# Linear attention with layer norm and a routed mixture-of-experts feed-forward

A Trainium2 kernel in raw Bass, and a series of changes to it. Each change is traced through the code, then its result is given.

The first phase, `block_a`, walks the batches in pairs with buffers indexed by `u`. PE forms the products, the Scalar engine does the softmax exponentials and normalization, the Vector engine does maxima, statistics and routing, Pool does the norm factors and scatters slot entries, and SP loads inputs and stores `x1_sb` and `alone`. The second phase, `block_b`, runs each expert in blocks of 256 slots, and Pool, PE, the Scalar engine and the Vector engine read the number of blocks from `plan`. Pool gathers rows by index, PE multiplies with weights split into high and low parts, the Scalar engine applies GELU, the Vector engine sums and normalizes into `y`, and Pool puts the rows out by index. Counting semaphores order all of this, including dependencies between instructions of one engine.

## The inputs

The reference program's inputs, by name, type and shape:

~~~text
L0_attn_x: float32 [16, 1024, 256]
L0_attn_Wq: float32 [256, 256]
L0_attn_Wk: float32 [256, 256]
L0_attn_Wv: float32 [256, 256]
L0_attn_Wo: float32 [256, 256]
L0_attn_bo: float32 [256]
L0_ffn_wr: float32 [8, 256]
L0_ffn_w1: float32 [8, 256, 1024]
L0_ffn_b1: float32 [8, 1024]
L0_ffn_w2: float32 [8, 1024, 256]
L0_ffn_b2: float32 [8, 256]
~~~

## The kernel

This version passes the check below. Parts that the changes do not touch are left out, as marked.

~~~python
import numpy as np
import concourse.bass as bass
from concourse import mybir
from contextlib import ExitStack
def build(nc, x, x_t, wq, wk, wv_t, wo, wo_t, bo, bo_t, wr_t, w1, b1_t, w2, b2, out):
    F = mybir.dt.float32
    R = mybir.dt.float32r
    I = mybir.dt.int32
    ALU = mybir.AluOpType
    ACT = mybir.ActivationFunctionType
    X = mybir.AxisListType.X
    NB, N, D = x.shape
    E, _, FF = w1.shape
    P = 128
    T = NB * N
    TILES = N // P
    PAIRS = TILES // 2
    DK = D // P
    FT = FF // P
    CAP = max(8, int(T * 2 // E * 1.25))
    SLOTS = E * CAP
    TCOLS = SLOTS // P
    BLK = 256
    UNITS = 4
    BT = BLK // P
    BLOCKS = CAP // BLK
    HEADS = 16
    CTX_SCALE = 1.0 / float(np.sqrt(D // HEADS)) / D
    EPS = 1e-5
    DROPPED = float(2 ** 23)
# ... lines 31 to 33 left out
    x1_dram = nc.dram_tensor("x1_rows", (T + BLK, D), F, kind="Internal").ap()
    EW = 4
    table_dram = nc.dram_tensor("slot_table", (SLOTS, EW), I, kind="Internal").ap()
# ... lines 37 to 41 left out
    with outer:
        def sem(name):
            return outer.enter_context(nc.semaphore(name))
        def sems(name, n):
            return [sem(f"{name}{i}") for i in range(n)]
        apart = sem("apart")
        def wait_apart(eng, which, value):
            eng.wait_ge(which, value)
            eng.sem_inc(apart, 1)
        def keep(name, shape, dt=F):
            return outer.enter_context(nc.sbuf_tensor(name, shape, dt))
# ... lines 53 to 62 left out
        def load_expert(sp, e):
            sp.dma_start(w_raw[:, 0:W1].rearrange("p (k f) -> p k f", k=DK),
                         w1[e, :, :].rearrange("(k p) f -> p k f", p=P)).then_inc(w_loaded, 16)
            sp.dma_start(w_raw[:, W1:2 * W1].rearrange("p (k d) -> p k d", k=FT),
                         w2[e, :, :].rearrange("(k p) d -> p k d", p=P)).then_inc(w_loaded, 16)
        with ExitStack() as phase:
            def sb(name, shape, dt=F):
                return phase.enter_context(nc.sbuf_tensor(name, shape, dt))
            def ps(name, shape):
                return phase.enter_context(nc.psum_tensor(name, shape, F))
            DX = D + E
# ... lines 74 to 185 left out
                def load_xt(b):
                    sp.dma_start(xt_raw[:, :].rearrange("p (k n) -> p k n", k=DK), xt_rows[b]).then_inc(xt_loaded, 16)
                def load_x(b, u):
                    sp.dma_start(x_raw[u][:, :, 0:D], x_rows[b].rearrange("p (t d) -> p t d", d=D)).then_inc(x_loaded[u], 16)
                def column_chunks(w):
                    return w.rearrange("(k p) d -> p k d", p=P)
# ... lines 192 to 214 left out
                def store_alone(b):
                    sp.wait_ge(alone_done, b + 1)
                    sp.dma_start(out_store[b], alone[:, :, :].rearrange("p t d -> p (t d)")).then_inc(alone_stored, 16)
                def body(pair, u, x_left=True, xt_left=True):
                    b = pair * 2 + u
                    if x_left:
                        sp.wait_ge(r_done, (b + 1) * TILES)
                        load_x(b + 2, u)
                    if not (isinstance(pair, int) and pair == 0 and u == 0):
                        store_alone(b - 1)
                    if xt_left:
                        sp.wait_ge(xt_lo_done, b + 4)
                        load_xt(b + 4)
                    sp.wait_ge(x1_done, b + 1)
                    sp.dma_start(x1_store[b].rearrange("p (t d) -> p t d", d=D), x1_sb[u][:, :, 0:D]).then_inc(x1_stored[u], 16)
# ... lines 230 to 245 left out
            def _(pool):
                count = [0]
                def made(ins):
                    count[0] += 1
                    ins.then_inc(const_step, 1)
                    pool.wait_ge(const_step, count[0])
# ... lines 252 to 284 left out
                def norm_again(b, u):
                    if not (isinstance(b, int) and b < 2):
                        pool.wait_ge(alone_done, b - 1)
                    nc.gpsimd.tensor_tensor(again[u][:, :], mean_var[:, :, 1], rstd[:, :], ALU.mult).then_inc(again_step, 1)
                    pool.wait_ge(again_step, 3 * b + 1)
                    nc.gpsimd.tensor_tensor(again[u][:, :], again[u][:, :], rstd[:, :], ALU.mult).then_inc(again_step, 1)
                    wait_apart(pool, again_step, 3 * b + 2)
                    nc.gpsimd.tensor_scalar(again[u][:, :], again[u][:, :], EPS, None, ALU.add).then_inc(again_step, 1)
                    pool.wait_ge(again_step, 3 * b + 3)
                    nc.gpsimd.tensor_tensor(again[u][:, :], again[u][:, :], minus_half[:, :], ALU.pow).then_inc(again_done, 1)
                def scatter(b, u):
                    wait_apart(pool, slots_ready, b + 1)
                    for t in range(TILES):
                        for c in range(2):
                            pool.indirect_dma_start(
                                out=table_dram, out_offset=bass.IndirectOffsetOnAxis(ap=where[u][:, c, t:t + 1], axis=0),
                                in_=entry[u][:, c, t, :], in_offset=None,
                                bounds_check=SLOTS - 1, oob_is_err=False).then_inc(entries_written[u], 16)
                pool.wait_ge(pads_stored, 16 * (1 + BT))
                def body(pair, u, first, last):
                    b = pair * 2 + u
                    if not first:
                        norm_chain(b - 1)
                        norm_again(b - 1, 1 - u)
                        scatter(b - 1, 1 - u)
# ... lines 310 to 316 left out
            def _(act):
                def split_xt_hi(b, u, first=False):
                    act.wait_ge(xt_loaded, 16 * (b + 1))
                    if not first:
                        act.wait_ge(k_ready, PAIRS * (b - 1))
                    nc.scalar.activation(xt_hi[u], xt_raw[:, :], ACT.Copy).then_inc(xt_hi_done, 1)
                def k_softmax(b, u, o):
                    act.wait_ge(k_max_done, DK * b + o + 1)
                    nc.scalar.activation(k_exp[:, o, :], k_ps[:, :], ACT.Exp, bias=nk_max[:, u, o:o + 1],
                                         accum_out=zk[:, u, o:o + 1]).then_inc(k_exp_done, 1)
                def q_softmax(b, u, j, x_free=None):
                    act.wait_ge(q_max_done, PAIRS * b + j + 1)
                    for t in (2 * j, 2 * j + 1):
                        nc.scalar.activation(q_exp[u][:, t, :], q_ps[:, t % 2, 0:D], ACT.Exp,
                                             bias=nq_max[:, u, t:t + 1], accum_out=zq[:, u, t:t + 1]).then_inc(q_exp_done, 1)
                    if x_free is not None:
                        act.wait_ge(r_done, x_free)
                    nc.scalar.activation(x_raw[u][:, 2 * j:2 * j + 2, D:DX], q_ps[:, :, D:DX], ACT.Copy).then_inc(lx_done, 1)
                def normalize(b, u, half):
                    if half == 0:
                        act.wait_ge(norm_ready, b + 1)
                    for t in range(half * TILES // 2, (half + 1) * TILES // 2):
                        ins = nc.scalar.activation(x1_sb[u][:, t, 0:D], x1_sb[u][:, t, 0:D], ACT.Identity,
                                                   bias=nshift[:, t:t + 1], scale=rstd[:, t:t + 1])
                    if half:
                        ins.then_inc(x1_done, 1)
                def renormalize(b, u):
                    act.wait_ge(again_done, b + 1)
                    if not (isinstance(b, int) and b == 0):
                        act.wait_ge(alone_stored, 16 * b)
                    for t in range(TILES):
                        ins = nc.scalar.activation(alone[:, t, :], x1_sb[u][:, t, 0:D], ACT.Copy, scale=again[u][:, t:t + 1])
                    ins.then_inc(alone_done, 1)
                def gate_exp(b):
                    act.wait_ge(gap_ready, b + 1)
                    nc.scalar.activation(gap_exp[:, :], gap[:, :], ACT.Exp).then_inc(gap_exp_done, 1)
                split_xt_hi(0, 0, True)
                for j in range(PAIRS):
                    if j == 1:
                        split_xt_hi(1, 1, True)
                    if j % 2 == 1:
                        k_softmax(0, 0, j // 2)
                    q_softmax(0, 0, j)
                def split_weights_hi(half):
                    if half == 0:
                        act.wait_ge(w_loaded, 32)
                        act.wait_ge(k_ready, PAIRS * NB)
                    nc.scalar.activation(w_hi[0][:, half * W1:(half + 1) * W1], w_raw[:, half * W1:(half + 1) * W1],
                                         ACT.Copy).then_inc(w_hi_done, 1)
                def body(pair, u, first, last):
                    b = pair * 2 + u
                    more = not last
                    split_next = not (isinstance(pair, int) and pair == NB // 2 - 1)
                    def kt_out(j):
                        act.wait_ge(kt_ready, PAIRS * b + j + 1)
                        if j >= 2:
                            act.wait_ge(kt_used, PAIRS * b + j - 1)
                        elif not first:
                            act.wait_ge(kt_used, PAIRS * b)
                        nc.scalar.activation(kt[:, j % 2, :], t_ps[:, j % 2, :], ACT.Copy).then_inc(kt_done, 1)
                    def qt(j):
                        act.wait_ge(qt_ready, PAIRS * b + j + 1)
                        if j >= 2:
                            act.wait_ge(o_ready, TILES * b + 2 * j - 2)
                        elif not first:
                            act.wait_ge(o_ready, TILES * b - 2 + 2 * j)
                        nc.scalar.activation(qt_hi[:, j % 2, :], t_ps[:, j % 2, :], ACT.Copy).then_inc(qt_hi_done, 1)
                    kt_out(0)
                    kt_out(1)
                    if more:
                        q_softmax(b + 1, 1 - u, 0, None if first else TILES * b)
                    if last:
                        split_weights_hi(0)
                    kt_out(2)
                    if last:
                        split_weights_hi(1)
                    if split_next:
                        split_xt_hi(b + 2, u)
                    kt_out(3)
                    if more:
                        q_softmax(b + 1, 1 - u, 1)
                    if not first and not (isinstance(b, int) and b == 1):
                        renormalize(b - 2, u)
                    if not first:
                        gate_exp(b - 1)
                    act.wait_ge(kt_used, PAIRS * (b + 1))
                    if not first:
                        act.wait_ge(m_ready, b)
                    nc.scalar.activation(g_hi[:, :, :], g_sum, ACT.Copy).then_inc(g_hi_done, 1)
                    if not first:
                        normalize(b - 1, 1 - u, 0)
                    if more:
                        q_softmax(b + 1, 1 - u, 2)
                    act.wait_ge(m_raw_done, DK * (b + 1))
                    if not first:
                        act.wait_ge(o_ready, TILES * b)
                    nc.scalar.activation(m_hi[:, :, :], m_raw[:, :, :], ACT.Copy).then_inc(m_hi_done, 1)
                    qt(0)
                    qt(1)
                    if more:
                        k_softmax(b + 1, 1 - u, 0)
                        q_softmax(b + 1, 1 - u, 3)
                    qt(2)
                    qt(3)
                    if not first:
                        normalize(b - 1, 1 - u, 1)
                    if more:
                        k_softmax(b + 1, 1 - u, 1)
                batches(act, body, peeled=2)
                gate_exp(NB - 1)
                for half in range(2):
                    normalize(NB - 1, 1, half)
                renormalize(NB - 2, 0)
                act.wait_ge(x1_done, NB)
                renormalize(NB - 1, 1)
                nc.scalar.activation(warm[:, :], rstd[:, 0:1], ACT.Gelu_apprx_tanh)
            @block_a.vector
            def _(dve):
                V = nc.vector
                dve.wait_ge(wr_mean_ready, 1)
                dve.wait_ge(wr_loaded, 16)
                dve.wait_ge(kq_loaded, 32)
                wr_c = wq_in[:, :, D:DX]
                V.scalar_tensor_tensor(wr_c, o_ps[:, 0:E].rearrange("p (a e) -> p a e", a=1).broadcast_to([P, DK, E]),
                                       -1.0 / D, wr_sb[:, :, :], ALU.mult, ALU.add).then_inc(wr_done, 1)
                V.tensor_copy(wk_hi[:, :, :], wk_in).then_inc(kq_step, 1)
                dve.wait_ge(wr_done, 1)
# ... lines 444 to 447 left out
                def split_xt_lo(b, u):
                    dve.wait_ge(xt_hi_done, b + 1)
                    V.tensor_tensor(xt_lo[u], xt_raw[:, :], xt_hi[u].bitcast(F), ALU.subtract).then_inc(xt_lo_done, 1)
# ... lines 451 to 457 left out
                def k_maximum(b, u, o):
                    dve.wait_ge(k_ready, PAIRS * b + 2 * o + 2)
                    V.reduce_max(nk_max[:, u, o:o + 1], k_ps[:, :], X, negate=True).then_inc(k_max_done, 1)
                def q_maximum(b, u, j):
                    dve.wait_ge(q_ready, PAIRS * b + j + 1)
                    V.reduce_max(nq_max[:, u, 2 * j:2 * j + 2], q_ps[:, :, 0:D], X, negate=True).then_inc(q_max_done, 1)
# ... lines 464 to 480 left out
                ROUTE_STEPS = 25
                def router(b, u, state):
                    logit = x1_sb[u][:, :, D:DX]
                    def step(ins):
                        ins.then_inc(route_step, 1)
                        state["k"] += 1
                        dve.wait_ge(route_step, ROUTE_STEPS * b + state["k"])
# ... lines 488 to 502 left out
                    def scale_gap():
                        dve.wait_ge(norm_ready, b + 1)
                        V.tensor_tensor(gap[:, :], gap[:, :], rstd[:, :], ALU.mult).then_inc(gap_ready, 1)
                    def ranked():
                        dve.wait_ge(rank_ready, b + 1)
                        step(V.tensor_tensor(slot[:, :, :], rank_ps, over_tiles(slot_next[:, :]), ALU.add))
                        V.tensor_tensor(slot_next[:, :], slot_next[:, :], total_ps, ALU.add)
                    def place():
                        step(V.tensor_tensor(late[:, :, :], slot[:, :, :], over_tiles(slot_end[:, :]), ALU.is_ge))
                        step(V.scalar_tensor_tensor(slot[:, :, :], late[:, :, :], DROPPED, slot[:, :, :], ALU.mult, ALU.add))
                    def address(pair, scattered):
                        both = slot[:, :, :].rearrange("p (a t) e -> p a t e", a=1).broadcast_to([P, 2, TILES, E])
                        step(V.tensor_tensor(pick[:, :, :, :], pick[:, :, :, :], both, ALU.mult))
# ... lines 516 to 522 left out
                        if scattered:
                            dve.wait_ge(entries_written[u], 16 * 2 * TILES * pair)
                            step(V.tensor_scalar(entry[u][:, :, :, 0], entry[u][:, :, :, 0], 2 * N, None, ALU.add))
                        else:
# ... lines 527 to 539 left out
                        assert state["k"] == ROUTE_STEPS, state["k"]
                    return choose, scale_gap, ranked, place, address, gates
                def split_weights_lo(half):
                    part = slice(half * W1, (half + 1) * W1)
                    dve.wait_ge(w_hi_done, half + 1)
                    V.tensor_tensor(w_lo[0][:, part], w_raw[:, part], w_hi[0][:, part].bitcast(F), ALU.subtract).then_inc(w_split, 1)
                def statistics(b, u):
                    for t in range(TILES):
                        V.bn_stats(stats[:, t, :], x1_sb[u][:, t, 0:D]).then_inc(stats_done, 1)
                    if not (isinstance(b, int) and b == 0):
                        dve.wait_ge(again_done, b)
                    wait_apart(dve, stats_done, TILES * (b + 1))
                    for t in range(TILES):
                        ins = V.bn_aggr(mean_var[:, t, :], stats[:, t, :])
                    ins.then_inc(mean_done, 1)
                def body(pair, u, first, last):
                    b = pair * 2 + u
                    prev = pair if u == 1 else pair - 1
                    more = not last
                    split_next = not (isinstance(pair, int) and pair == NB // 2 - 1)
# ... lines 560 to 575 left out
                    dve.wait_ge(z_done, 3 * b + 2)
                    V.tensor_scalar(rzk[:, :], rzk[:, :], CTX_SCALE, None, ALU.mult).then_inc(z_done, 1)
                    if not first:
                        scale_gap()
# ... lines 580 to 592 left out
                    for o in range(DK):
                        V.scalar_tensor_tensor(m_raw[:, o, :], m_ps[o], rzk[:, o:o + 1], bo_sb[:, :],
                                               ALU.mult, ALU.add).then_inc(m_raw_done, 1)
                    if not first and not last:
                        gates()
                    dve.wait_ge(m_hi_done, b + 1)
                    V.tensor_tensor(m_lo[:, :, :], m_raw[:, :, :], m_hi[:, :, :].bitcast(F), ALU.subtract).then_inc(m_lo_done, 1)
                    def qt(j):
                        dve.wait_ge(qt_hi_done, PAIRS * b + j + 1)
                        V.tensor_tensor(qt_lo[:, j % 2, :], t_ps[:, j % 2, :], qt_hi[:, j % 2, :].bitcast(F),
                                        ALU.subtract).then_inc(qt_lo_done, 1)
                    def residual(j):
                        if j == 0:
                            dve.wait_ge(lx_done, PAIRS * (b + 1))
                            if not (isinstance(pair, int) and pair == 0):
                                dve.wait_ge(x1_stored[u], 16 * pair)
                                dve.wait_ge(alone_done, b - 1)
                        for t in (2 * j, 2 * j + 1):
                            dve.wait_ge(o_ready, TILES * b + t + 1)
                            V.scalar_tensor_tensor(x1_sb[u][:, t, :], y_at[t % 2], rzq[:, t:t + 1], x_raw[u][:, t, :],
                                                   ALU.mult, ALU.add).then_inc(r_done, 1)
                    qt(0)
                    if more:
                        k_maximum(b + 1, 1 - u, 0)
                    qt(1)
                    if more:
# ... lines 619 to 640 left out
                gates()
                steps = 0
                def plan_next(ins):
                    nonlocal steps
                    ins.then_inc(plan_step, 1)
                    steps += 1
                    dve.wait_ge(plan_step, steps)
                plan_next(V.tensor_tensor(counts[:, :], slot_next[:, :], slot_base[:, :], ALU.subtract))
                plan_next(V.memset(blocks_f[:, :], 0.0))
                plan_next(V.tensor_scalar(blocks_f[:, 0:E], counts[:, :], float(BLK * 4), 4.0, ALU.is_gt, ALU.add))
                for k in range(5, BLOCKS):
                    plan_next(V.tensor_scalar(slot_base[:, :], counts[:, :], float(BLK * k), None, ALU.is_gt))
                    plan_next(V.tensor_tensor(blocks_f[:, 0:E], blocks_f[:, 0:E], slot_base[:, :], ALU.add))
                for e in range(E):
                    plan_next(V.tensor_tensor(blocks_f[:, E + e + 1:E + e + 2], blocks_f[:, E + e:E + e + 1],
                                              blocks_f[:, e:e + 1], ALU.add))
                plan_next(V.tensor_copy(plan[:, 0:2 * E + 1], blocks_f[:, :]))
                dve.wait_ge(w_split, 2)
            @block_a.tensor
            def _(pe):
                def product(dst, a, b, start, stop):
                    nc.tensor.matmul(dst, a[0], b[0], start=start, stop=False)
                    nc.tensor.matmul(dst, a[0], b[1], start=False, stop=False)
                    return nc.tensor.matmul(dst, a[1], b[0], start=False, stop=stop)
# ... lines 665 to 668 left out
                ins.then_inc(wr_mean_ready, 1)
                def k_logits(b, u, j, start_of_all=False):
                    o, h = j // 2, j % 2
                    if h == 0 and not (start_of_all and o == 0):
# ... lines 673 to 679 left out
                    ins.then_inc(k_ready, 1)
                def q_logits(b, u, j, start_of_all=False):
                    if j == 0:
                        pe.wait_ge(xt_lo_done, b + 1)
# ... lines 684 to 692 left out
                def rank(b):
# ... lines 694 to 701 left out
                    ins.then_inc(rank_ready, 1)
                def body(pair, u, first, last):
                    b = pair * 2 + u
                    more = not last
# ... lines 706 to 766 left out
                    def q_next(j):
                        if more:
                            q_logits(b + 1, 1 - u, j)
                    def k_next(j):
                        if more:
                            k_logits(b + 1, 1 - u, j)
# ... lines 773 to 820 left out
        with ExitStack() as phase:
            def sb(name, shape, dt=F):
                return phase.enter_context(nc.sbuf_tensor(name, shape, dt))
            def ps(name, shape):
                return phase.enter_context(nc.psum_tensor(name, shape, F))
# ... lines 826 to 850 left out
            next_done, base_done, base_loaded = sem("next_done"), sem("base_done"), sem("base_loaded")
            var_done, root_done = sem("var_done"), sem("root_done")
            sum_step, base_ready, last_ready, put_idx_ready = sem("sum_step"), sem("base_ready"), sem("last_ready"), sem("put_idx_ready")
            xt_ready, bt_hi_done, bt_lo_done = sem("xt_ready"), sem("bt_hi_done"), sem("bt_lo_done")
            h_ready, gelu_done, h_hi_done, h_lo_done, h_used = (
                sem("h_ready"), sem("gelu_done"), sem("h_hi_done"), sem("h_lo_done"), sem("h_used"))
            y_raw_done, y_done, b2_loaded = sem("y_raw_done"), sem("y_done"), sem("b2_loaded")
            block_b = phase.enter_context(nc.Block())
            def blocks_of(eng, e):
                return (eng.value_load(plan[0:1, bass.ds(e, 1)], min_val=4, max_val=BLOCKS),
                        eng.value_load(plan[0:1, bass.ds(e + E, 1)], min_val=0, max_val=(E - 1) * BLOCKS))
            def all_blocks(eng):
                return eng.value_load(plan[0:1, 2 * E:2 * E + 1], min_val=4 * E, max_val=E * BLOCKS)
            def experts(eng, body, between=None, first_body=None):
                with eng.Fori(0, E // 2) as half:
                    for eu in range(2):
                        if between is not None:
                            between(half, eu)
                        blocks, before = blocks_of(eng, half * 2 + eu)
                        if first_body is not None:
                            first_body(before, half * 2 + eu, eu)
                        with eng.Fori(0 if first_body is None else 1, blocks) as block:
                            body(before + block, half * 2 + eu, eu)
# ... lines 874 to 881 left out
            def _(pool):
                G = nc.gpsimd
                G.memset(table[:, 0:BT, :], 0).then_inc(table_padded, 1)
                G.memset(table[:, BT + TCOLS:, :], 0).then_inc(table_padded, 1)
                G.memset(minus_half[:, :], -0.5).then_inc(table_padded, 1)
                pool.wait_ge(table_padded, 3)
                for w in range(2):
                    G.iota(table[:, 0:BT, w], pattern=[[P, BT]], base=T, channel_multiplier=1).then_inc(table_padded, 1)
                    G.iota(table[:, BT + TCOLS:, w].rearrange("p (a t) -> p a t", t=BT), pattern=[[0, 1], [P, BT]], base=T, channel_multiplier=1).then_inc(table_padded, 1)
                pool.wait_ge(table_padded, 7)
                pool.wait_ge(table_loaded, 16)
                EC = CAP // P
                G.tensor_copy(table[:, BT:BT + EC, :], table_in[:, 0:EC, :]).then_inc(table_padded, 1)
                pool.wait_ge(table_padded, 8)
                def column(n, w):
                    return table[:, bass.ds(n * BT, BT), w]
                def gather(n):
                    G.tensor_copy(pick_idx[:, :], column(n + 1, 0)).then_inc(idx_ready, 1)
                    wait_apart(pool, idx_ready, n + 1)
                    for t in range(BT):
                        pool.indirect_dma_start(
                            out=rows[:, t, :], out_offset=None, in_=x1_dram,
                            in_offset=bass.IndirectOffsetOnAxis(ap=pick_idx[:, t:t + 1], axis=0)).then_inc(gathered, 16)
                def root(n):
                    pool.wait_ge(var_done, n + 1)
                    G.tensor_tensor(rstd[:, :], rstd[:, :], minus_half[:, :], ALU.pow).then_inc(root_done, 1)
                def take_up_sums(n):
                    pool.wait_ge(base_done, n + 1)
                    G.tensor_copy(base_idx[:, :], column(n + 1, 1)).then_inc(base_ready, 1)
                    wait_apart(pool, base_ready, n + 1)
                    for t in range(BT):
                        pool.indirect_dma_start(
                            out=base[:, t, :], out_offset=None, in_=out_dram,
                            in_offset=bass.IndirectOffsetOnAxis(ap=base_idx[:, t:t + 1], axis=0),
                            bounds_check=T - 1, oob_is_err=False).then_inc(base_loaded, 16)
                def scalars(n):
                    G.tensor_copy(put_gate[:, :], column(n, 2).bitcast(F))
                    G.tensor_copy(put_last[:, :], column(n, 3).bitcast(F)).then_inc(last_ready, 1)
                    wait_apart(pool, last_ready, n + 1)
                    G.tensor_scalar(put_part[:, :], put_last[:, :], -1.0, 1.0, ALU.mult, ALU.add).then_inc(put_ready, 1)
                def put(n, more=True):
                    pool.wait_ge(put_done, 16 * BT * n + 16)
                    G.tensor_copy(put_idx[:, :], column(n, 0)).then_inc(put_idx_ready, 1)
                    pool.wait_ge(y_done, n + 1)
                    if more:
                        scalars(n + 1)
                    wait_apart(pool, put_idx_ready, n + 1)
                    for t in range(BT):
                        pool.indirect_dma_start(
                            out=out_dram, out_offset=bass.IndirectOffsetOnAxis(ap=put_idx[:, t:t + 1], axis=0),
                            in_=y[:, t, :], in_offset=None,
                            bounds_check=T - 1, oob_is_err=False).then_inc(put_done, 16)
                G.tensor_copy(put_idx[:, :], table[:, 0:BT, 0]).then_inc(table_padded, 1)
                pool.wait_ge(y_raw_done, 1)
                wait_apart(pool, table_padded, 9)
                pool.indirect_dma_start(
                    out=out_dram, out_offset=bass.IndirectOffsetOnAxis(ap=put_idx[:, 0:1], axis=0),
                    in_=y_raw[:, 0, :], in_offset=None,
                    bounds_check=T - 1, oob_is_err=False).then_inc(put_done, 16)
                gather(0)
                scalars(0)
                for e in range(1, E):
                    before = pool.value_load(plan[0:1, E + e:E + e + 1], min_val=4 * e, max_val=e * BLOCKS)
                    G.tensor_copy(table[:, bass.ds(before * BT + BT, EC), :],
                                  table_in[:, e * EC:(e + 1) * EC, :]).then_inc(table_padded, 1)
                    pool.wait_ge(table_padded, 9 + e)
                def first_body(n, e, eu):
                    pool.wait_ge(next_done, n + 1)
                    gather(n + 1)
                    root(n)
                    put(n)
                    pool.wait_ge(put_done, 16 * BT * (n + 1) + 16)
                    take_up_sums(n)
                def body(n, e, eu):
                    pool.wait_ge(next_done, n + 1)
                    gather(n + 1)
                    take_up_sums(n)
                    root(n)
                    put(n)
                experts(pool, body, first_body=first_body)
                total = all_blocks(pool)
                root(total)
                put(total, False)
                pool.wait_ge(put_done, 16 * BT * (total + 1) + 16)
                pool.wait_ge(gathered, 16 * BT * (total + 1))
            @block_b.scalar
            def _(act):
                def split_hi(n):
                    act.wait_ge(xt_ready, n + 1)
                    nc.scalar.activation(xt_hi[:, :, :].rearrange("p k n -> p (k n)"), t_ps[:, :], ACT.Copy).then_inc(bt_hi_done, 1)
                def keep_rows(n):
                    if not (isinstance(n, int) and n == 0):
                        act.wait_ge(base_done, n)
                    act.wait_ge(gathered, 16 * BT * (n + 1))
                    nc.scalar.activation(x1_next[:, :, :], rows[:, :, :], ACT.Copy).then_inc(next_done, 1)
                split_hi(0)
                keep_rows(0)
                def body(n, e, eu):
                    for g in range(UNITS):
                        wait_apart(act, h_ready, n * UNITS + g + 1)
                        for i in range(2):
                            half = h_ps[:, g, i * BLK:(i + 1) * BLK]
                            nc.scalar.activation(half, half, ACT.Gelu_apprx_tanh,
                                                 bias=b1_sb[:, bass.ds(e * FT + 2 * g + i, 1)]).then_inc(gelu_done, 1)
                        act.wait_ge(gelu_done, n * FT + 2 * g + 2)
                        nc.scalar.activation(h_hi[:, g, :], h_ps[:, g, :], ACT.Copy).then_inc(h_hi_done, 1)
                    split_hi(n + 1)
                    keep_rows(n + 1)
                experts(act, body)
            @block_b.vector
            def _(dve):
                V = nc.vector
                V.memset(base[:, :, :], 0.0)
                V.memset(y_raw[:, :, :], 0.0).then_inc(y_raw_done, 1)
                def split_lo(n):
                    dve.wait_ge(bt_hi_done, n + 1)
                    V.tensor_tensor(xt_lo[:, :, :].rearrange("p k n -> p (k n)"), t_ps[:, :],
                                    xt_hi[:, :, :].rearrange("p k n -> p (k n)").bitcast(F), ALU.subtract).then_inc(bt_lo_done, 1)
                STEPS = 6
                def add_up(n):
# ... lines 1002 to 1005 left out
                    for t in range(BT):
                        ins = V.scalar_tensor_tensor(y_raw[:, t, :], y_raw[:, t, :], put_gate[:, t:t + 1], base[:, t, :],
                                                     ALU.mult, ALU.add)
                    ins.then_inc(sum_step, 1)
                def next_base(n):
                    dve.wait_ge(sum_step, STEPS * n + 1)
                    dve.wait_ge(next_done, n + 1)
                    V.tensor_copy(base[:, :, :], x1_next[:, :, :]).then_inc(base_done, 1)
                def spread(n):
                    dve.wait_ge(sum_step, STEPS * n + 1)
                    for t in range(BT):
                        ins = V.bn_stats(stats[:, t, :], y_raw[:, t, :])
                    ins.then_inc(sum_step, 1)
                    wait_apart(dve, sum_step, STEPS * n + 2)
                    for t in range(BT):
                        ins = V.bn_aggr(mean_var[:, t, :], stats[:, t, :])
                    ins.then_inc(sum_step, 1)
                    dve.wait_ge(sum_step, STEPS * n + 3)
                    V.tensor_scalar(rstd[:, :], mean_var[:, :, 1], EPS, None, ALU.add).then_inc(var_done, 1)
                    V.tensor_tensor(mean[:, :], mean_var[:, :, 0], put_last[:, :], ALU.mult).then_inc(sum_step, 1)
                def factors(n):
                    dve.wait_ge(root_done, n + 1)
                    V.tensor_tensor(rstd[:, :], rstd[:, :], put_last[:, :], ALU.mult).then_inc(sum_step, 1)
                    dve.wait_ge(sum_step, STEPS * n + 5)
                    V.tensor_tensor(rstd[:, :], rstd[:, :], put_part[:, :], ALU.add).then_inc(sum_step, 1)
                def finish_rows(n):
                    dve.wait_ge(sum_step, STEPS * n + 6)
                    dve.wait_ge(put_done, 16 * BT * n + 16)
                    for t in range(BT):
                        ins = V.tensor_scalar(y[:, t, :], y_raw[:, t, :], mean[:, t:t + 1], rstd[:, t:t + 1], ALU.subtract, ALU.mult)
                    ins.then_inc(y_done, 1)
                split_lo(0)
                dve.wait_ge(b2_loaded, 16)
                CH = 2 * DK * FF // 8
                def body(n, e, eu, turn=None, split=False):
                    late = turn == 1
                    if not late:
                        add_up(n)
                        next_base(n)
                    for g in range(UNITS):
                        dve.wait_ge(h_hi_done, n * UNITS + g + 1)
                        V.tensor_tensor(h_lo[:, g, :], h_ps[:, g, :], h_hi[:, g, :].bitcast(F), ALU.subtract).then_inc(h_lo_done, 1)
                        if late and g == 1:
                            add_up(n)
                            next_base(n)
                        if g == (2 if late else 0):
                            spread(n)
                        if g == (3 if late else 1):
                            factors(n)
                            finish_rows(n)
                        if g == UNITS - 1:
                            split_lo(n + 1)
                        if split and turn != 1 and (g >= 1 if turn != 3 else g >= 2):
                            piece = {0: 0, 2: 3, 3: 6}[turn] + g - (1 if turn != 3 else 2)
                            part = slice(piece * CH, (piece + 1) * CH)
                            dve.wait_ge(w_loaded, 32 * (e + 2))
                            V.tensor_copy(w_hi[1 - eu][:, part], w_raw[:, part]).then_inc(w_split, 1)
                            dve.wait_ge(w_split, 3 + e * 16 + piece * 2)
                            V.tensor_tensor(w_lo[1 - eu][:, part], w_raw[:, part], w_hi[1 - eu][:, part].bitcast(F),
                                            ALU.subtract).then_inc(w_split, 1)
                    dve.wait_ge(y_done, n + 1)
                    wait_apart(dve, h_used, (n + 1) * UNITS)
                    V.tensor_tensor(y_raw[:, :, :], y_ps[:, :, :],
                                    b2_sb[:, bass.ds(e * D, D)].rearrange("p (a d) -> p a d", a=1).broadcast_to([P, BT, D]),
                                    ALU.add).then_inc(y_raw_done, 1)
                def expert(half, eu, last):
                    e = half * 2 + eu
                    blocks, before = blocks_of(dve, e)
                    for turn in range(4):
                        body(before + turn, e, eu, turn, not last)
                    with dve.Fori(4, blocks) as block:
                        body(before + block, e, eu)
                with dve.Fori(0, E // 2 - 1) as half:
                    for eu in range(2):
                        expert(half, eu, False)
                expert(E // 2 - 1, 0, False)
                expert(E // 2 - 1, 1, True)
                total = all_blocks(dve)
                add_up(total)
# ... lines 1085 to 1088 left out
            def _(pe):
# ... lines 1090 to 1096 left out
                transpose_rows(0)
                def between(half, eu):
                    wait_apart(pe, w_split, 2 + 16 * (half * 2 + eu))
                def body(n, e, eu):
                    def up(g):
                        if g == 0:
                            pe.wait_ge(bt_lo_done, n + 1)
                        for f in (2 * g, 2 * g + 1):
                            for i in range(3 * DK):
                                k, part = i // 3, i % 3
                                w = (w_hi, w_hi, w_lo)[part][eu]
                                v = (xt_hi, xt_lo, xt_hi)[part]
                                c = k * FF + f * P
                                ins = nc.tensor.matmul(h_ps[:, g, (f % 2) * BLK:(f % 2 + 1) * BLK], w[:, c:c + P], v[:, k, :],
                                                       start=(i == 0), stop=(i == 3 * DK - 1))
                        ins.then_inc(h_ready, 1)
                    def down(g):
                        pe.wait_ge(h_lo_done, n * UNITS + g + 1)
                        if g == 0:
                            pe.wait_ge(y_raw_done, n + 1)
                        for f in (2 * g, 2 * g + 1):
                            c = W1 + f * D
                            for t in range(BT):
                                h = (f % 2) * BLK + t * P
                                for part in range(3):
                                    w = (w_hi, w_hi, w_lo)[part][eu]
                                    v = (h_hi, h_lo, h_hi)[part]
                                    ins = nc.tensor.matmul(y_ps[:, t, :], v[:, g, h:h + P], w[:, c:c + D],
                                                           start=(f == 0 and t == 0 and part == 0),
                                                           stop=(f == FT - 1 and t == BT - 1 and part == 2),
                                                           skip_group_check=True)
                        ins.then_inc(h_used, 1)
                    up(0)
                    up(1)
                    up(2)
                    down(0)
                    up(3)
                    transpose_rows(n + 1)
                    down(1)
                    down(2)
                    down(3)
                experts(pe, body, between)
def kernel(L0_attn_x, L0_attn_Wq, L0_attn_Wk, L0_attn_Wv, L0_attn_Wo, L0_attn_bo,
# ... lines 1140 to 1143 left out
    NB, N, D = x.shape
    P, TILES = 128, N // 128
    E, FF = L0_ffn_b1.shape
# ... lines 1147 to 1158 left out
    args = [nc.dram_tensor(f"in_{n}", a.shape, mybir.dt.from_np(a.dtype), kind="ExternalInput").ap() for n, a in arrays.items()]
    out = nc.dram_tensor("out", (NB, N, D), mybir.dt.float32, kind="ExternalOutput").ap()
# ... lines 1161 to 1164 left out
~~~

## The check

Each version is built for the chip and then run in the instruction-level simulator with its race detector on. The run must end, and the outputs must be finite and agree with the reference within bounds. A version can fail by a data race (a PSUM bank conflict among them), a semaphore race, a deadlock, NaN or inf, wrong values, a read of memory that it has not written, or a refusal by the build. The simulator fills memory that was never written with NaN and refuses most reads of bytes that still belong to an earlier tile.

## Change 1, to the kernel above

~~~diff
--- before.py
+++ after.py
@@ -1063,7 +1063,6 @@
                             dve.wait_ge(w_split, 3 + e * 16 + piece * 2)
                             V.tensor_tensor(w_lo[1 - eu][:, part], w_raw[:, part], w_hi[1 - eu][:, part].bitcast(F),
                                             ALU.subtract).then_inc(w_split, 1)
-                    dve.wait_ge(y_done, n + 1)
                     wait_apart(dve, h_used, (n + 1) * UNITS)
                     V.tensor_tensor(y_raw[:, :, :], y_ps[:, :, :],
                                     b2_sb[:, bass.ds(e * D, D)].rearrange("p (a d) -> p a d", a=1).broadcast_to([P, BT, D]),
~~~

The change removes the Vector engine's wait on `y_done` that stood before the write of `y_raw` from `y_ps` at the end of each block. Two things are to be checked: whether every read of `y_raw` by `finish_rows(n)` is ordered before that write when `turn == 1`, and whether the remaining wait on `h_used` gives the same order in all other passes.

With `turn == 1`, `late` is true, so `factors(n)` and `finish_rows(n)` are called at `g == 3`, behind unit 3's `h_lo` subtraction. `finish_rows(n)` waits for `sum_step` at 6n + 6 and for `put_done`, then issues two `tensor_scalar` reads of `y_raw`. After them come `split_lo(n + 1)`, no weight piece because of `turn != 1`, and the `h_used` wait. `h_used` reaches 4(n + 1) when `down(3)` ends, and `down(3)` waited only for that earlier `h_lo`. `bt_hi_done` comes from the Scalar engine. The last Vector instruction known to be complete is therefore the second one of `factors(n)`.

In the other passes `finish_rows(n)` is issued at `g == 1`, ahead of the `h_lo` of units 2 and 3. The Trainium skill's page "PSUM — Partial Sum Buffer" calls the Vector queue strict FIFO, so there `h_used` covers the reads.

In turn 1 nothing does. On the Vector engine issue order alone is not an order to the check, and the write of `y_raw` from `y_ps` races with the reads in `finish_rows(n)`.

Verdict: it fails with a data race.

Result: the version failed with a data race.

~~~text
RaceCondition: Single-core race (core 0)
WRITE(y_raw) without proper synchronization with prior op READ(y_raw) which is DVE instruction #1335, but this WRITE is only synchronized with DVE instructions through #1334.
Prior Instruction I-5599 : DVE TensorScalarPtr wait:S[put_done]>=R[DVE_tmp_5596] out=[dt.float32@y_set:[[512, 128], [1, 256]]] in=[dt.float32@y_raw_set:[[512, 128], [1, 256]], dt.float32@mean_b_set:[[2, 128], [1, 1]], dt.float32@rstd_b_set:[[2, 128], [1, 1]]] op0=AluOpType.subtract reverse0=False op1=AluOpType.mult reverse1=False apply_transpose=False is_tensor_scalar_addr=False is_scalar_tensor_tensor=False is_tensor_tensor_scan=False negate_second_output=False 
[cut]
~~~

## Change 2, to the kernel above

~~~diff
--- before.py
+++ after.py
@@ -546,8 +546,6 @@
                 def statistics(b, u):
                     for t in range(TILES):
                         V.bn_stats(stats[:, t, :], x1_sb[u][:, t, 0:D]).then_inc(stats_done, 1)
-                    if not (isinstance(b, int) and b == 0):
-                        dve.wait_ge(again_done, b)
                     wait_apart(dve, stats_done, TILES * (b + 1))
                     for t in range(TILES):
                         ins = V.bn_aggr(mean_var[:, t, :], stats[:, t, :])
~~~

The change removes the Vector engine's wait on `again_done` between the `bn_stats` and `bn_aggr` steps of `statistics`. Two things are to be checked: whether the read of `mean_var` by `norm_again(b - 1)` on Pool is finished before `bn_aggr` for batch `b` writes it, and whether the wait on `stats_done` still puts all of the batch's `stats` before `bn_aggr`.

On Pool, `body` for batch b calls `norm_again(b - 1, 1 - u)`. Its first multiply reads `mean_var[:, :, 1]`, and its fourth instruction raises `again_done`. `mean_var` carries no `u` index, so `bn_aggr` for batch b writes the same bytes. The other Vector waits that reach back to this chain stop short of it. `dve.wait_ge(alone_done, b - 1)` in `residual` stands for `renormalize(b - 2)`, which waited for `norm_again(b - 2)`, and it is skipped in pair 0. The `entries_written[u]` wait covers scatters of earlier pairs only. `norm_ready`, awaited in `scale_gap`, is raised by neither `norm_again` nor `scatter`. In the lines printed, `again_step` is waited on by Pool alone. With `again_done` gone, no wait says that the read for batch b - 1 has happened.

`stats_done` rises by one for each of the `TILES` calls of `bn_stats`, so `TILES * (b + 1)` still means that all of batch b is in `stats`. That place holds, but it counts Vector work and says nothing about Pool.

`bn_aggr` for batch 1 can replace batch 0's variance while `norm_again(0)` still has to read it. This is a data race on `mean_var`.

Verdict: it fails with a data race.

Result: the version failed with a data race.

~~~text
RaceCondition: Single-core race (core 0)
WRITE(mean_var) without proper synchronization with prior op READ(mean_var) which is Pool instruction #31, but this WRITE is only synchronized with Pool instructions through #30.
Prior Instruction I-242 :  PL TensorTensor out=[dt.float32@again0_set:[[8, 128], [1, 8]]] in=[dt.float32@mean_var_set+1:[[16, 128], [2, 8]], dt.float32@rstd_set:[[8, 128], [1, 8]]] op=AluOpType.mult  update:S[again_step]++1
Current Instruction I-1750 : DVE BNStatsAggregate out=[dt.float32@mean_var_set:[[16, 128], [1, 2]]] in=[dt.float32@stats_set:[[48, 128], [1, 6]]] 
~~~

## Change 3, to the kernel above

~~~diff
--- before.py
+++ after.py
@@ -1055,15 +1055,14 @@
                             finish_rows(n)
                         if g == UNITS - 1:
                             split_lo(n + 1)
-                        if split and turn != 1 and (g >= 1 if turn != 3 else g >= 2):
-                            piece = {0: 0, 2: 3, 3: 6}[turn] + g - (1 if turn != 3 else 2)
+                        if turn is not None and g >= 2:
+                            piece = turn * 2 + g - 2
                             part = slice(piece * CH, (piece + 1) * CH)
                             dve.wait_ge(w_loaded, 32 * (e + 2))
                             V.tensor_copy(w_hi[1 - eu][:, part], w_raw[:, part]).then_inc(w_split, 1)
                             dve.wait_ge(w_split, 3 + e * 16 + piece * 2)
                             V.tensor_tensor(w_lo[1 - eu][:, part], w_raw[:, part], w_hi[1 - eu][:, part].bitcast(F),
                                             ALU.subtract).then_inc(w_split, 1)
-                    dve.wait_ge(y_done, n + 1)
                     wait_apart(dve, h_used, (n + 1) * UNITS)
                     V.tensor_tensor(y_raw[:, :, :], y_ps[:, :, :],
                                     b2_sb[:, bass.ds(e * D, D)].rearrange("p (a d) -> p a d", a=1).broadcast_to([P, BT, D]),
@@ -1072,7 +1071,7 @@
                     e = half * 2 + eu
                     blocks, before = blocks_of(dve, e)
                     for turn in range(4):
-                        body(before + turn, e, eu, turn, not last)
+                        body(before + turn, e, eu, None if last else turn)
                     with dve.Fori(4, blocks) as block:
                         body(before + block, e, eu)
                 with dve.Fori(0, E // 2 - 1) as half:
~~~

The change spreads the weight split evenly, two pieces in each of four turns, gives the last expert `turn=None`, and removes the wait on `y_done` before `y_raw` is written. Two things are to be checked: whether the pieces cover the weights once each in the order that the `w_split` counts assume, and whether `finish_rows(n)` has read `y_raw` before that write in every turn.

The new condition takes `g` 2 and 3 in turns 0 to 3, so `piece = turn * 2 + g - 2` runs through 0 to 7, each once and in order. `w_split` stands at 2 after the first phase and each piece adds 2. The copy of a piece is therefore increment 2 + 16e + 2·piece + 1, the value awaited by `3 + e * 16 + piece * 2`. Sixteen per expert match `between`, the four turns run unconditionally and the plan gives every expert at least four blocks, and the last expert, with `None`, splits nothing.

`finish_rows(n)` is issued at `g == 1` in turns 0, 2 and 3, and at `g == 3` in turn 1. In each of them a piece's `tensor_copy` is issued afterwards and its `w_split` increment is awaited. The Trainium skill's page "PSUM — Partial Sum Buffer" calls the Vector queue strict FIFO, so the reads of `y_raw` are over by then.

With `turn` None the reads stand at `g == 1`. `h_used` at 4(n + 1) needs `down(3)`, which needed unit 3's `h_lo`, issued after the reads. Every pass orders the write.

Verdict: it passes the check.

Result: the version passed the check.

## Change 4, to the kernel above

~~~diff
--- before.py
+++ after.py
@@ -647,8 +647,8 @@
                     dve.wait_ge(plan_step, steps)
                 plan_next(V.tensor_tensor(counts[:, :], slot_next[:, :], slot_base[:, :], ALU.subtract))
                 plan_next(V.memset(blocks_f[:, :], 0.0))
-                plan_next(V.tensor_scalar(blocks_f[:, 0:E], counts[:, :], float(BLK * 4), 4.0, ALU.is_gt, ALU.add))
-                for k in range(5, BLOCKS):
+                plan_next(V.tensor_scalar(blocks_f[:, 0:E], counts[:, :], float(BLK * 5), 5.0, ALU.is_gt, ALU.add))
+                for k in range(6, BLOCKS):
                     plan_next(V.tensor_scalar(slot_base[:, :], counts[:, :], float(BLK * k), None, ALU.is_gt))
                     plan_next(V.tensor_tensor(blocks_f[:, 0:E], blocks_f[:, 0:E], slot_base[:, :], ALU.add))
                 for e in range(E):
@@ -1063,7 +1063,6 @@
                             dve.wait_ge(w_split, 3 + e * 16 + piece * 2)
                             V.tensor_tensor(w_lo[1 - eu][:, part], w_raw[:, part], w_hi[1 - eu][:, part].bitcast(F),
                                             ALU.subtract).then_inc(w_split, 1)
-                    dve.wait_ge(y_done, n + 1)
                     wait_apart(dve, h_used, (n + 1) * UNITS)
                     V.tensor_tensor(y_raw[:, :, :], y_ps[:, :, :],
                                     b2_sb[:, bass.ds(e * D, D)].rearrange("p (a d) -> p a d", a=1).broadcast_to([P, BT, D]),
~~~

The change raises the planned minimum from four blocks per expert to five, leaves the bounds in `blocks_of` alone, and removes the wait on `y_done` before `y_raw` is written. Two things are to be checked: whether `finish_rows(n)` has read `y_raw` before that write in every turn, and whether each count in `plan` covers its expert's rows and stays within the loaded bounds.

The turns still come from `for turn in range(4)`, and `body` sets `late = turn == 1`. In turn 1 the Vector engine issues unit 3's `h_lo` subtraction first, then `factors(n)`, then the two reads of `y_raw` in `finish_rows(n)`, then `split_lo(n + 1)`. The split condition excludes `turn == 1`, so no `w_split` wait follows. What remains is `h_used` at 4(n + 1), which `down(3)` raises after waiting for `h_lo_done` at 4n + 4. That subtraction precedes the reads. No wait between `finish_rows(n)` and the write of `y_raw` from `y_ps` depends on either read, so in turn 1 the two are unordered. In the other passes the reads stand at `g == 1`, ahead of the last two `h_lo`, and `h_used` covers them.

The plan itself holds. A count up to 1280 gives 5 blocks, and each further threshold 256k adds one, up to 5 + 1 + (BLOCKS - 6) = BLOCKS. The old lower bounds 4, 4e and 4E lie below 5, 5e and 5E.

The removed wait leaves a data race on `y_raw`.

Verdict: it fails with a data race.

Result: the version failed with a data race.

~~~text
RaceCondition: Single-core race (core 0)
WRITE(y_raw) without proper synchronization with prior op READ(y_raw) which is DVE instruction #1333, but this WRITE is only synchronized with DVE instructions through #1332.
Prior Instruction I-5595 : DVE TensorScalarPtr wait:S[put_done]>=R[DVE_tmp_5592] out=[dt.float32@y_set:[[512, 128], [1, 256]]] in=[dt.float32@y_raw_set:[[512, 128], [1, 256]], dt.float32@mean_b_set:[[2, 128], [1, 1]], dt.float32@rstd_b_set:[[2, 128], [1, 1]]] op0=AluOpType.subtract reverse0=False op1=AluOpType.mult reverse1=False apply_transpose=False is_tensor_scalar_addr=False is_scalar_tensor_tensor=False is_tensor_tensor_scan=False negate_second_output=False 
[cut]
~~~

## Change 5, to the kernel above

~~~diff
--- before.py
+++ after.py
@@ -338,15 +338,15 @@
                     for t in range(half * TILES // 2, (half + 1) * TILES // 2):
                         ins = nc.scalar.activation(x1_sb[u][:, t, 0:D], x1_sb[u][:, t, 0:D], ACT.Identity,
                                                    bias=nshift[:, t:t + 1], scale=rstd[:, t:t + 1])
-                    if half:
-                        ins.then_inc(x1_done, 1)
+                    ins.then_inc(x1_done, 1)
                 def renormalize(b, u):
                     act.wait_ge(again_done, b + 1)
                     if not (isinstance(b, int) and b == 0):
-                        act.wait_ge(alone_stored, 16 * b)
-                    for t in range(TILES):
-                        ins = nc.scalar.activation(alone[:, t, :], x1_sb[u][:, t, 0:D], ACT.Copy, scale=again[u][:, t:t + 1])
-                    ins.then_inc(alone_done, 1)
+                        act.wait_ge(alone_stored, 32 * b)
+                    for half in range(2):
+                        for t in range(half * TILES // 2, (half + 1) * TILES // 2):
+                            ins = nc.scalar.activation(alone[:, t, :], x1_sb[u][:, t, 0:D], ACT.Copy, scale=again[u][:, t:t + 1])
+                        ins.then_inc(alone_done, 1)
                 def gate_exp(b):
                     act.wait_ge(gap_ready, b + 1)
                     nc.scalar.activation(gap_exp[:, :], gap[:, :], ACT.Exp).then_inc(gap_exp_done, 1)
@@ -427,7 +427,7 @@
                 for half in range(2):
                     normalize(NB - 1, 1, half)
                 renormalize(NB - 2, 0)
-                act.wait_ge(x1_done, NB)
+                act.wait_ge(x1_done, 2 * NB)
                 renormalize(NB - 1, 1)
                 nc.scalar.activation(warm[:, :], rstd[:, 0:1], ACT.Gelu_apprx_tanh)
             @block_a.vector
@@ -605,8 +605,8 @@
                         if j == 0:
                             dve.wait_ge(lx_done, PAIRS * (b + 1))
                             if not (isinstance(pair, int) and pair == 0):
-                                dve.wait_ge(x1_stored[u], 16 * pair)
-                                dve.wait_ge(alone_done, b - 1)
+                                dve.wait_ge(x1_stored[u], 32 * pair)
+                                dve.wait_ge(alone_done, 2 * b - 2)
                         for t in (2 * j, 2 * j + 1):
                             dve.wait_ge(o_ready, TILES * b + t + 1)
                             V.scalar_tensor_tensor(x1_sb[u][:, t, :], y_at[t % 2], rzq[:, t:t + 1], x_raw[u][:, t, :],
@@ -647,8 +647,8 @@
                     dve.wait_ge(plan_step, steps)
                 plan_next(V.tensor_tensor(counts[:, :], slot_next[:, :], slot_base[:, :], ALU.subtract))
                 plan_next(V.memset(blocks_f[:, :], 0.0))
-                plan_next(V.tensor_scalar(blocks_f[:, 0:E], counts[:, :], float(BLK * 4), 4.0, ALU.is_gt, ALU.add))
-                for k in range(5, BLOCKS):
+                plan_next(V.tensor_scalar(blocks_f[:, 0:E], counts[:, :], float(BLK * 5), 5.0, ALU.is_gt, ALU.add))
+                for k in range(6, BLOCKS):
                     plan_next(V.tensor_scalar(slot_base[:, :], counts[:, :], float(BLK * k), None, ALU.is_gt))
                     plan_next(V.tensor_tensor(blocks_f[:, 0:E], blocks_f[:, 0:E], slot_base[:, :], ALU.add))
                 for e in range(E):
@@ -857,10 +857,10 @@
             y_raw_done, y_done, b2_loaded = sem("y_raw_done"), sem("y_done"), sem("b2_loaded")
             block_b = phase.enter_context(nc.Block())
             def blocks_of(eng, e):
-                return (eng.value_load(plan[0:1, bass.ds(e, 1)], min_val=4, max_val=BLOCKS),
+                return (eng.value_load(plan[0:1, bass.ds(e, 1)], min_val=5, max_val=BLOCKS),
                         eng.value_load(plan[0:1, bass.ds(e + E, 1)], min_val=0, max_val=(E - 1) * BLOCKS))
             def all_blocks(eng):
-                return eng.value_load(plan[0:1, 2 * E:2 * E + 1], min_val=4 * E, max_val=E * BLOCKS)
+                return eng.value_load(plan[0:1, 2 * E:2 * E + 1], min_val=5 * E, max_val=E * BLOCKS)
             def experts(eng, body, between=None, first_body=None):
                 with eng.Fori(0, E // 2) as half:
                     for eu in range(2):
@@ -941,7 +941,7 @@
                 gather(0)
                 scalars(0)
                 for e in range(1, E):
-                    before = pool.value_load(plan[0:1, E + e:E + e + 1], min_val=4 * e, max_val=e * BLOCKS)
+                    before = pool.value_load(plan[0:1, E + e:E + e + 1], min_val=5 * e, max_val=e * BLOCKS)
                     G.tensor_copy(table[:, bass.ds(before * BT + BT, EC), :],
                                   table_in[:, e * EC:(e + 1) * EC, :]).then_inc(table_padded, 1)
                     pool.wait_ge(table_padded, 9 + e)
~~~

The change increments `x1_done` and `alone_done` once per half batch, doubles several wait values on them and on the store semaphores, and raises the minimum blocks per expert to five. Two things are to be checked: whether the stores raise `x1_stored` and `alone_stored` to the doubled values, and whether each remaining wait on `x1_done` or `alone_done` still implies that both halves are written.

Each `x1` store adds 16 to `x1_stored[u]`, one store per pair. Before pair 1 that gives 16, but the residual now waits for 32, which only the store of pair 1 itself can supply. `alone_stored` also gains 16 per batch, and `renormalize(1)` now waits for 32, which includes the store of the batch that it has yet to write. The doubled values are wrong, but they first matter after batch 0.

`x1_done` now rises to 1 after tiles 0 to 3 of batch 0 and to 2 after tiles 4 to 7. SP still runs `sp.wait_ge(x1_done, b + 1)`, so for batch 0 it goes on at 1 and starts a DMA that reads `x1_sb[u][:, :, 0:D]`, all the tiles. `normalize(b - 1, 1 - u, 1)` comes later on the Scalar engine, after `qt(3)`, and rewrites the upper tiles in place. That engine never waits on `x1_stored`.

The store's read of `x1_sb[0]` and the second half's write are unordered, so rows can leave before they are normalized. This race in batch 0 precedes the first doubled wait. `store_alone`, waiting for `alone_done` at `b + 1`, has the same fault.

Verdict: it fails with a data race.

Result: the version failed with a data race.

~~~text
RaceCondition: Single-core race (core 0)
WRITE(x1_sb0) without proper synchronization with prior op READ(x1_sb0) that updates x1_stored0 to 16, but this WRITE only waited on x1_stored0 >= 0. The prior op is SDMA packets on HWDGE queue of SP (qSPDynamicHW) engines 0,1,2,3,4,5,6,7,8,9,10,11,12,13,14,15 (#22 on engine 0).
Prior Instruction I-81 :  SP DMACopy wait:S[x1_done]>=1 out=[dt.float32@x1_rows_set:[[256, 1024], [1, 1], [1, 256]]] in=[dt.float32@x1_sb0_set:[[2112, 128], [264, 8], [1, 256]]] queue=qSPDynamicHW mode=Copy oob_is_err=True cce_op=AluOpType.bypass single_packet=False ant_dge_precooked=False  update:S[x1_stored0]+=16
[cut]
~~~

## Change 6, to the kernel above

~~~diff
--- before.py
+++ after.py
@@ -647,8 +647,8 @@
                     dve.wait_ge(plan_step, steps)
                 plan_next(V.tensor_tensor(counts[:, :], slot_next[:, :], slot_base[:, :], ALU.subtract))
                 plan_next(V.memset(blocks_f[:, :], 0.0))
-                plan_next(V.tensor_scalar(blocks_f[:, 0:E], counts[:, :], float(BLK * 4), 4.0, ALU.is_gt, ALU.add))
-                for k in range(5, BLOCKS):
+                plan_next(V.tensor_scalar(blocks_f[:, 0:E], counts[:, :], float(BLK * 5), 5.0, ALU.is_gt, ALU.add))
+                for k in range(6, BLOCKS):
                     plan_next(V.tensor_scalar(slot_base[:, :], counts[:, :], float(BLK * k), None, ALU.is_gt))
                     plan_next(V.tensor_tensor(blocks_f[:, 0:E], blocks_f[:, 0:E], slot_base[:, :], ALU.add))
                 for e in range(E):
@@ -857,10 +857,10 @@
             y_raw_done, y_done, b2_loaded = sem("y_raw_done"), sem("y_done"), sem("b2_loaded")
             block_b = phase.enter_context(nc.Block())
             def blocks_of(eng, e):
-                return (eng.value_load(plan[0:1, bass.ds(e, 1)], min_val=4, max_val=BLOCKS),
+                return (eng.value_load(plan[0:1, bass.ds(e, 1)], min_val=5, max_val=BLOCKS),
                         eng.value_load(plan[0:1, bass.ds(e + E, 1)], min_val=0, max_val=(E - 1) * BLOCKS))
             def all_blocks(eng):
-                return eng.value_load(plan[0:1, 2 * E:2 * E + 1], min_val=4 * E, max_val=E * BLOCKS)
+                return eng.value_load(plan[0:1, 2 * E:2 * E + 1], min_val=5 * E, max_val=E * BLOCKS)
             def experts(eng, body, between=None, first_body=None):
                 with eng.Fori(0, E // 2) as half:
                     for eu in range(2):
@@ -888,11 +888,11 @@
                 for w in range(2):
                     G.iota(table[:, 0:BT, w], pattern=[[P, BT]], base=T, channel_multiplier=1).then_inc(table_padded, 1)
                     G.iota(table[:, BT + TCOLS:, w].rearrange("p (a t) -> p a t", t=BT), pattern=[[0, 1], [P, BT]], base=T, channel_multiplier=1).then_inc(table_padded, 1)
-                pool.wait_ge(table_padded, 7)
+                pool.wait_ge(table_padded, 6)
                 pool.wait_ge(table_loaded, 16)
                 EC = CAP // P
                 G.tensor_copy(table[:, BT:BT + EC, :], table_in[:, 0:EC, :]).then_inc(table_padded, 1)
-                pool.wait_ge(table_padded, 8)
+                pool.wait_ge(table_padded, 7)
                 def column(n, w):
                     return table[:, bass.ds(n * BT, BT), w]
                 def gather(n):
@@ -941,7 +941,7 @@
                 gather(0)
                 scalars(0)
                 for e in range(1, E):
-                    before = pool.value_load(plan[0:1, E + e:E + e + 1], min_val=4 * e, max_val=e * BLOCKS)
+                    before = pool.value_load(plan[0:1, E + e:E + e + 1], min_val=5 * e, max_val=e * BLOCKS)
                     G.tensor_copy(table[:, bass.ds(before * BT + BT, EC), :],
                                   table_in[:, e * EC:(e + 1) * EC, :]).then_inc(table_padded, 1)
                     pool.wait_ge(table_padded, 9 + e)
~~~

The change raises the minimum blocks per expert from four to five in the plan and the value bounds, and lowers two Pool waits on `table_padded` by one. Two things are to be checked: whether the first `tensor_copy` of `table_in` into `table` is complete before `gather(0)` and `scalars(0)` read it, and whether the planned counts cover every expert's rows within the new bounds.

Ahead of `gather(0)`, `table_padded` is raised by three memsets, four iotas, the first copy of `table_in` and the copy into `put_idx`, nine in all. The wait of 6 leaves the fourth iota open. It writes `table[:, BT + TCOLS:, 1]`, while the `table_in` copy writes columns `BT:BT + EC`, so they do not overlap. The wait of 7 leaves that copy open, and the next instruction reads `table[:, 0:BT, 0]`, filled by the first iota at increment 4. `wait_apart(pool, table_padded, 9)` is unchanged and stands ahead of `gather(0)` and `scalars(0)`. All nine are complete when `column(1, 0)` is read.

The plan gives 5 blocks, one more when the count exceeds 1280, and one more for each k from 6 to BLOCKS - 1 whose 256k is exceeded. That is the count divided by 256 and rounded up, never under 5, and at most 5 + 1 + (BLOCKS - 6) = BLOCKS. The sum over e experts lies between 5e and e·BLOCKS, inside each bound. The four turns plus `dve.Fori(4, blocks)` still make `blocks` passes, as on the other engines.

Verdict: it passes the check.

Result: the version passed the check.
